# A change to a kernel

A Trainium2 kernel in Tile for eight cores. Each change is traced through the code before it is run; then its result is given, and at the end why.

## The inputs

From the reference program:

~~~python
kernel_name = 'mk_cond_resid_d2_seqx_r2_06663a'
~~~

The reference program's inputs, by name, type and shape, before any split over the cores:

~~~text
x: bfloat16 [32, 128, 512]
cond_2048: bfloat16 [32, 1024]
L0_cond_q_weight: bfloat16 [512, 512]
L0_cond_k_weight: bfloat16 [512, 512]
L0_cond_v_weight: bfloat16 [512, 512]
L0_cond_w_weight: bfloat16 [512, 512]
L0_cond_u_weight: bfloat16 [512, 512]
L1_cond_W_in: bfloat16 [2048, 512]
L1_cond_W_conv: bfloat16 [1024, 1, 4]
L1_cond_b_conv: bfloat16 [1024]
L1_cond_ln_g: bfloat16 [1024]
L1_cond_ln_b: bfloat16 [1024]
L1_cond_W_xproj: bfloat16 [48, 1024]
L1_cond_W_dt: bfloat16 [16, 16]
L1_cond_b_dt: bfloat16 [16]
L1_cond_A_log: bfloat16 [16]
L1_cond_D: bfloat16 [1024]
L1_cond_W_out: bfloat16 [512, 1024]
~~~

## The kernel

This version passes the check below.

~~~python
from concourse import mybir, bass
from concourse.dve_ops import TENSOR_ADD_SAT
dt = mybir.dt
ALU = mybir.AluOpType
AF = mybir.ActivationFunctionType
AX = mybir.AxisListType
BF, F32, F16, I32 = dt.bfloat16, dt.float32, dt.float16, dt.int32
ET = mybir.EngineType
P = 128
B = 4
T = 128
NTOK = B * T
CH = 16
NCH = T // CH
TL = 32
NM = T // TL
NT = TL * B
def input_shard_spec():
    d8 = ("core_a", "core_b", "hbm")
    return {"x": (d8, None, None), "cond_2048": (d8, None)}
def kernel(tc, ins, outs):
    nc = tc.nc
    out = outs[0]
    sb_cm = tc.sbuf_pool(name="sb", bufs=1)
    ps_cm = tc.psum_pool(name="ps", bufs=1)
    with sb_cm as sb, ps_cm as ps, nc.allow_low_precision(reason="0/1 masks, max rounded to bf16"):
        cur = [sb]
        def S(shape, d, name, tag=None, bufs=1):
            return cur[0].tile(shape, d, name=name, tag=tag or name, bufs=bufs)
        cnt = [0]
        ROT = ["mm", "w", "mm", "y", "mm", "w", "mm", "y"]
        NB = {"mm": 4, "w": 2, "y": 2}
        def PS(shape, d=F32, tag=None):
            if tag is None:
                tag = ROT[cnt[0] % 8]
                cnt[0] += 1
            return ps.tile(shape, d, name="ps_" + tag, tag=tag, bufs=NB[tag])
        mm = nc.tensor.matmul
        V, G, A = nc.vector, nc.gpsimd, nc.scalar
        ms = tc.manual_schedule(engines={ET.PE, ET.Activation, ET.DVE, ET.Pool})
        ms.__enter__()
        A.preload_act_table_set("natural_log_exp_and_others")
        cnd = S([P, 1024], BF, "cnd")
        WT = {"w": S([P, 4, 512], BF, "WTw")}
        WinT = S([P, 4, 2048], BF, "WinT")
        WxT = S([P, 8, 48], BF, "WxT")
        WoT = S([P, 8, 512], BF, "WoT")
        vecr = S([P, P], BF, "vecr")
        wxdt = S([16, 1024], BF, "wxdt")
        wcn = S([8, 512], BF, "wcn")
        outT = S([P, 4, T, B], BF, "outT")
        tu2 = S([P, 4, T, B], BF, "tu2")
        V.memset(vecr[:], 0.0)
        l0 = tc.sbuf_pool(name="l0", bufs=1)
        lp = l0.__enter__()
        x_sb = lp.tile([P, B, 512], BF, name="x_sb")
        cn4 = lp.tile([B, 1024], BF, name="cn4")
        nc.sync.dma_start(out=cn4[:], in_=ins["cond_2048"][:, :])
        nc.sync.dma_start(out=x_sb[:], in_=ins["x"].rearrange("b t h -> t b h"))
        for k in ("q", "k", "v", "u", "w"):
            if k != "w":
                WT[k] = lp.tile([P, 4, 512], BF, name="WT" + k)
            nc.sync.dma_start_transpose(out=WT[k][:], in_=ins[f"L0_cond_{k}_weight"][:, :])
        for i, k in enumerate(("ln_g", "ln_b", "D", "b_conv")):
            nc.sync.dma_start(out=vecr[8 * i:8 * i + 8, :], in_=ins["L1_cond_" + k].rearrange("(j p) -> j p", p=P))
        nc.sync.dma_start(out=vecr[32:33, 0:16], in_=ins["L1_cond_A_log"].rearrange("(a d) -> a d", a=1))
        nc.sync.dma_start(out=vecr[33:34, 0:16], in_=ins["L1_cond_b_dt"].rearrange("(a d) -> a d", a=1))
        nc.sync.dma_start(out=vecr[64:80, 0:16], in_=ins["L1_cond_W_dt"][:, :])
        nc.sync.dma_start(out=wxdt[:], in_=ins["L1_cond_W_xproj"][32:48, :])
        nc.sync.dma_start(out=wcn[:], in_=ins["L1_cond_W_conv"].rearrange("(j p) o k -> j (p o k)", p=P))
        nc.sync.dma_start_transpose(out=WinT[:], in_=ins["L1_cond_W_in"][:, :])
        nc.sync.dma_start_transpose(out=WxT[:], in_=ins["L1_cond_W_xproj"][:, :])
        nc.sync.dma_start_transpose(out=WoT[:], in_=ins["L1_cond_W_out"][:, :])
        onesf = S([P, P], F32, "onesf")
        V.memset(onesf[:], 1.0)
        V.memset(cnd[:], 0.0)
        identf = S([P, P], F32, "identf")
        G.affine_select(out=identf[:], in_=onesf[:], pattern=[[-1, P]], base=0, channel_multiplier=1,
                        compare_op=ALU.is_equal, fill=0.0)
        ident = S([P, P], BF, "ident")
        V.tensor_copy(ident[:], identf[:])
        V.tensor_copy(cnd[0:B, :], cn4[:])
        onesm = S([P, P], BF, "onesm")
        V.memset(onesm[:], 1.0 / 1024)
        m8 = S([P, 2, 4], BF, "m8")
        tmask = S([P, CH], F32, "tmask")
        pair = S([P, 2, 64], F32, "pair")
        selc = S([P, 4], BF, "selc")
        sel = S([P, 4, P], BF, "sel")
        rep = S([16, 8, 16], BF, "rep")
        m32 = S([P, 32], F32, "m32")
        one1 = S([1, 1], F32, "one1")
        V.memset(one1[:], 1.0)
        bias2 = S([P, 1024], BF, "bias2")
        G.memset(bias2[:], 0.0)
        hot = S([P, B], BF, "hot")
        phalf = S([P, 2], F32, "phalf")
        V.memset(phalf[:], 0.5)
        negm = []
        for b in range(B):
            n = S([P, 4, 32], BF, f"negm{b}")
            V.memset(n[:], 0.0)
            negm.append(n)
        V.tensor_reduce(selc[:], identf[:].rearrange("p (j r) -> p r j", j=4)[:, 0:4, :], axis=AX.X, op=ALU.add)
        V.tensor_reduce(m8[:], identf[:].rearrange("p (b h d) -> p h b d", b=4, h=2), axis=AX.X, op=ALU.add)
        V.tensor_reduce(tmask[:], identf[:].rearrange("p (h t b) -> p t h b", h=2, b=4), axis=AX.XY, op=ALU.add)
        for h in range(2):
            V.tensor_reduce(pair[:, h, :], identf[:].rearrange("p (h n) -> p n h", h=2), axis=AX.X, op=ALU.add)
        V.tensor_reduce(m32[:], identf[:].rearrange("p (b n) -> p n b", b=4), axis=AX.X, op=ALU.add)
        G.tensor_copy(sel[:], selc[:].unsqueeze(2).to_broadcast([P, 4, P]))
        V.tensor_tensor(hot[:], ident[:, 0:B], ident[:, 4:5].to_broadcast([P, B]), op=ALU.add)
        G.tensor_copy(rep[:], ident[0:16, 0:16].unsqueeze(1).to_broadcast([16, 8, 16]))
        cur[0] = lp
        xn0T = S([P, 4, B, T], BF, "xn0T")
        xT = S([P, 4, T, B], BF, "xT")
        mv0 = S([P, B, 2], F32, "mv0")
        sq = {}
        pcT = PS([P, 8, B])
        for j in range(8):
            mm(pcT[:, j, :], cnd[:, 128 * j:128 * j + 128], ident[:, 0:B], start=True, stop=True)
        s2 = S([P, 8, B], BF, "s2")
        A.activation(s2[:], pcT[:], AF.Square)
        cTa = sb.tile([P, 8, B], F32, name="cTa")
        A.copy(cTa[:], pcT[:])
        xs = []
        cbs = []
        for b in range(B):
            pc = PS([P, 512])
            mm(pc[:], ident[:, b:b + 1].to_broadcast([P, P]), cnd[:, 0:512], start=True, stop=True)
            cb = S([P, 512], BF, "cb", bufs=4)
            A.copy(cb[:], pc[:])
            cbs.append(cb)
        st0 = []
        for b in range(B):
            x_ = S([P, 512], BF, f"xs{b}")
            (V if b < 2 else G).tensor_tensor(x_[:], x_sb[:, b, :], cbs[b][:], op=ALU.mult)
            xs.append(x_)
            st0.append(S([P, 6], F32, "st0", bufs=4))
            if b > 0:
                V.bn_stats(st0[b - 1][:], xs[b - 1][:])
        V.bn_stats(st0[3][:], xs[3][:])
        for b in range(B):
            V.bn_aggr(mv0[:, b, :], st0[b][:])
        ve0 = S([P, B], F32, "ve0")
        V.tensor_scalar_add(ve0[:], mv0[:, :, 1], 1e-5)
        def square(k, e):
            g_ = k in ("u", "w")
            sq[k] = S([P, 4, 512], BF, "sq" + k, tag="sqg" if g_ else "sqw", bufs=2 if g_ else 3)
            if e is A:
                A.activation(sq[k][:], WT[k][:], AF.Square)
            else:
                e.tensor_tensor(sq[k][:], WT[k][:], WT[k][:], op=ALU.mult)
        for b in range(B):
            pt = PS([P, 4, P], BF)
            for j in range(4):
                nc.tensor.transpose(pt[:, j, :], x_sb[:, b, 128 * j:128 * j + 128], ident[:])
            A.copy(xT[:, :, :, b], pt[:])
        ln0 = S([P, B], F32, "ln0")
        A.activation(ln0[:], ve0[:], AF.Ln)
        rs0 = S([P, B], F32, "rs0")
        A.activation(rs0[:], ln0[:], AF.Exp, scale=-0.5)
        square("k", A)
        def warm(n, cols=512):
            p = PS([P, 512])
            for _ in range(n):
                mm(p[:, 0:cols], ident[:], cnd[:, 0:cols], start=True, stop=True)
        warm(8)
        xn0s = []
        for b in range(B):
            xn0 = S([P, 512], BF, "xn0", bufs=4)
            V.tensor_scalar(xn0[:], xs[b][:], mv0[:, b, 0:1], rs0[:, b:b + 1], op0=ALU.subtract, op1=ALU.mult)
            xn0s.append(xn0)
        for b in range(B):
            pt = PS([P, 4, P], BF)
            for j in range(4):
                nc.tensor.transpose(pt[:, j, :], xn0s[b][:, 128 * j:128 * j + 128], ident[:])
            if b % 2 == 1:
                A.copy(xn0T[:, :, b, :], pt[:])
            else:
                V.tensor_copy(xn0T[:, :, b, :], pt[:])
        square("q", V)
        square("v", A)
        square("u", G)
        square("w", G)
        dcs = {}
        def dcoef_mm(ks):
            pd = PS([P, len(ks), 4, B])
            for i, k in enumerate(ks):
                o0 = 0 if k in ("q", "k", "v") else 4
                for ob in range(4):
                    for j in range(4):
                        mm(pd[:, i, ob, :], sq[k][:, j, 128 * ob:128 * ob + 128], s2[:, o0 + j, :], start=(j == 0), stop=(j == 3))
            return pd
        def dcoef_ev(ks, nm, pd):
            n = len(ks)
            de = S([P, n, 4, B], F32, "de" + nm)
            V.tensor_scalar_add(de[:], pd[:], 1e-8)
            dl = S([P, n, 4, B], F32, "dl" + nm)
            A.activation(dl[:], de[:], AF.Ln)
            dd = sb.tile([P, n, 4, B], F32, name="dd" + nm)
            A.activation(dd[:], dl[:], AF.Exp, scale=-0.5)
            for i, k in enumerate(ks):
                dcs[k] = dd[:, i]
        qT = S([P, 4, B, T], BF, "qT")
        kT = S([P, 4, B, T], BF, "kT")
        vsT = S([P, 4, T, B], BF, "vsT")
        vaug = S([P, B, 16, 33], BF, "vaug")
        G.memset(vaug[:, :, :, 32:33], 1.0)
        dqk = S([P, 4, B], F32, "dqk")
        sv = S([P, 4, B], F32, "sv")
        def proj(k, ob):
            p = PS([P, B, T])
            for j in range(4):
                mm(p[:], WT[k][:, j, 128 * ob:128 * ob + 128], xn0T[:, j, :, :], start=(j == 0), stop=(j == 3))
            return p
        for ob in range(4):
            pk_ = proj("k", ob)
            pq_ = proj("q", ob)
            if ob == 0:
                pd = dcoef_mm(("q", "k"))
                dcoef_ev(("q", "k"), "qk", pd)
                V.scalar_tensor_tensor(dqk[:], dcs["q"], 32.0 ** -0.5, dcs["k"], op0=ALU.mult, op1=ALU.mult)
            if ob == 2:
                pd = dcoef_mm(("v",))
                dcoef_ev(("v",), "v", pd)
                V.tensor_tensor(sv[:], dcs["v"], cTa[:, 4:8, :], op=ALU.mult)
            A.copy(kT[:, ob, :, :], pk_[:])
            V.tensor_tensor(qT[:, ob, :, :], pq_[:], dqk[:, ob, :].unsqueeze(2).to_broadcast([P, B, T]), op=ALU.mult)
        def smax(b, j):
            p = PS([P, 4, P])
            for i in range(4):
                mm(p[:, i, :], qT[32 * j:32 * j + 32, i, b, :], kT[32 * j:32 * j + 32, i, b, :], start=True, stop=True)
            V.tensor_reduce(negm[b][:, j, 0:4], p[:], axis=AX.X, op=ALU.max, negate=True)
        nmTs = {}
        def nmt(b):
            pn = PS([P, P], BF)
            nc.tensor.transpose(pn[:], negm[b][:].rearrange("p j r -> p (j r)"), ident[:])
            nmT = S([P, P], BF, "nmT", bufs=2)
            A.copy(nmT[:], pn[:])
            nmTs[b] = nmT
        for ob in range(4):
            p = proj("v", ob)
            smax(0, ob)
            smax(1, ob)
            for b in range(B):
                A.activation(vsT[:, ob, :, b], p[:, b, :], AF.Copy, scale=sv[:, ob, b:b + 1])
        nmt(0)
        cur[0] = sb
        pv = PS([P, P], BF)
        nc.tensor.transpose(pv[:], vecr[:], ident[:])
        vecb = S([P, 80], BF, "vecb")
        A.copy(vecb[:], pv[:, 0:80])
        pwc = PS([P, 4, 8], BF)
        for k in range(4):
            nc.tensor.transpose(pwc[:, k, :], wcn[:, :].rearrange("j (p k) -> j k p", k=4)[:, k, :], ident[0:8, 0:8])
        wconv = S([P, 4, 8], BF, "wconv")
        A.copy(wconv[:], pwc[:])
        pab = PS([P, 2])
        mm(pab[:], rep[:].rearrange("p a b -> p (a b)"), vecb[0:16, 32:34], start=True, stop=True)
        ab = S([P, 2], F32, "ab")
        A.copy(ab[:], pab[:])
        swt = S([P, 8], F32, "swt")
        V.tensor_reduce(swt[:], wconv[:].rearrange("p k j -> p j k"), axis=AX.X, op=ALU.add)
        bt2 = S([P, 8, 5], BF, "bt2")
        V.tensor_tensor(bt2[:, :, 0:4], cTa[:], swt[:].unsqueeze(2).to_broadcast([P, 8, B]), op=ALU.mult)
        V.tensor_copy(bt2[:, :, 4], vecb[:, 24:32])
        pb2 = PS([P, 1024], BF)
        for j in range(8):
            nc.tensor.transpose(pb2[0:5, 128 * j:128 * j + 128], bt2[:, j, :], ident[:])
        A.copy(bias2[0:5, :], pb2[0:5, :])
        dcv = S([P, 8, 4, P], BF, "dcv")
        for j in range(8):
            G.tensor_tensor(dcv[:, j, :, :], ident[:].unsqueeze(1).to_broadcast([P, 4, P]),
                            wconv[:, :, j].unsqueeze(2).to_broadcast([P, 4, P]), op=ALU.mult)
        dgm = S([P, 8, P], BF, "dgm")
        G.tensor_tensor(dgm[:], ident[:].unsqueeze(1).to_broadcast([P, 8, P]),
                        vecb[:, 0:8].unsqueeze(2).to_broadcast([P, 8, P]), op=ALU.mult)
        bbc = S([P, 512], BF, "bbc")
        dbc = S([P, 512], BF, "dbc")
        def rowbc(tl, r0):
            p = PS([P, 512])
            for h in range(2):
                for jj in range(4):
                    rr = r0 + 4 * h + jj
                    mm(p[64 * h:64 * h + 64, 128 * jj:128 * jj + 128], ident[:, rr:rr + 1].to_broadcast([P, 64]), vecr[:], start=True, stop=True)
            A.copy(tl[:], p[:])
        wr = S([P, 8, 3, 2, 16], BF, "wr")
        wg = S([P, 8, 3, 2, 16], BF, "wg")
        wg4 = S([P, 8, 3, 4, 32], BF, "wg4")
        def wprep():
            pw = PS([P, 8, 16])
            for j in range(8):
                mm(pw[:, j, :], wxdt[:, 128 * j:128 * j + 128], vecb[0:16, 64:80], start=True, stop=True)
            for h in range(2):
                for q in range(2):
                    G.tensor_copy(wr[:, :, q, h, :], WxT[:, :, 16 * q:16 * q + 16])
                A.copy(wr[:, :, 2, h, :], pw[:])
            G.tensor_tensor(wg[:].rearrange("p a q h d -> p a (q h d)"), wr[:].rearrange("p a q h d -> p a (q h d)"),
                            vecb[:, 0:8].unsqueeze(2).to_broadcast([P, 8, 96]), op=ALU.mult)
            for j in range(8):
                G.tensor_copy(wg4[:, j], wg[:, j].rearrange("p q h d -> p q (h d)").unsqueeze(2).to_broadcast([P, 3, 4, 32]))
        cst = S([P, 4], F32, "cst")
        acol = S([P, 1], F32, "acol")
        def cprep():
            pk = PS([P, 3, 32])
            for j in range(8):
                mm(pk[:], vecb[:, 8 + j:9 + j].to_broadcast([P, P]), wr[:, j, :, :, :].rearrange("p q h d -> p (q h d)"), start=(j == 0), stop=(j == 7))
            pkm = S([P, 3, 32], F32, "pkm")
            V.tensor_tensor(pkm[:], pk[:], m32[:].unsqueeze(1).to_broadcast([P, 3, 32]), op=ALU.mult)
            V.tensor_reduce(cst[:, 0:3], pkm[:], axis=AX.X, op=ALU.add)
            V.tensor_tensor(cst[:, 3:4], cst[:, 2:3], ab[:, 1:2], op=ALU.add)
        cur[0] = lp
        cur[0] = sb
        wprep()
        cur[0] = lp
        for b in range(B):
            pt = PS([P, 16, 32], BF)
            for ob in range(4):
                nc.tensor.transpose(pt[:, 4 * ob:4 * ob + 4, :].rearrange("p a d -> p (a d)"), vsT[:, ob, :, b], ident[:])
            A.copy(vaug[:, b, :, 0:32], pt[:])
        def upart(ob):
            p = PS([P, T, B])
            for j in range(4):
                mm(p[:], WT["u"][:, j, 128 * ob:128 * ob + 128], vsT[:, j, :, :], start=(j == 0), stop=(j == 3))
            tu = S([P, T, B], BF, "tu", bufs=2)
            A.copy(tu[:], p[:])
            tv = S([P, T, B], BF, "tv", bufs=2)
            G.tensor_tensor(tv[:], tu[:], dcs["u"][:, ob, :].unsqueeze(1).to_broadcast([P, T, B]), op=ALU.mult)
            G.tensor_tensor(tu2[:, ob, :, :], tv[:], xT[:, ob, :, :], op=ALU.add)
        def attn(b, j):
            nmT = nmTs[b]
            p = PS([P, 4, P])
            r = slice(32 * j, 32 * j + 32)
            for i in range(4):
                mm(p[:, i, :], sel[r, i, :], nmT[r, :], start=True, stop=False)
                mm(p[:, i, :], kT[r, i, b, :], qT[r, i, b, :], start=False, stop=True)
            pT = S([P, 4, P], BF, "pT", bufs=8)
            A.activation(pT[:], p[:], AF.Exp)
            return pT
        aos = {}
        dcoef_ev(("u", "w"), "uw", dcoef_mm(("u", "w")))
        def av(b, pts):
            pos = [PS([P, 8, 33]), PS([P, 8, 33])]
            for j in range(4):
                for i in range(4):
                    h = 4 * i + j
                    mm(pos[h // 8][:, h % 8, :], pts[j][:, i, :], vaug[:, b, h, :], start=True, stop=True)
            ao = S([P, 16, 32], BF, "ao", bufs=2)
            rd = S([P, 16], F32, "rd", bufs=2)
            for hh in range(2):
                V.reciprocal(rd[:, 8 * hh:8 * hh + 8], pos[hh][:, :, 32])
            for hh in range(2):
                V.tensor_tensor(ao[:, 8 * hh:8 * hh + 8, :], pos[hh][:, :, 0:32],
                                rd[:, 8 * hh:8 * hh + 8].unsqueeze(2).to_broadcast([P, 8, 32]), op=ALU.mult)
            aos[b] = ao
        def aot(b):
            ao = aos[b]
            pt = PS([P, 4, P], BF)
            for ob in range(4):
                nc.tensor.transpose(pt[:, ob, :], ao[:, 4 * ob:4 * ob + 4, :].rearrange("p a d -> p (a d)"), ident[:])
            A.copy(outT[:, :, :, b], pt[:])
        for b in range(B):
            if b + 1 < B:
                nmt(b + 1)
            pts = []
            for j in range(4):
                pts.append(attn(b, j))
                if b + 2 < B:
                    smax(b + 2, j)
            if b > 0:
                aot(b - 1)
            upart(b)
            av(b, pts)
        cur[0] = sb
        rowbc(bbc, 8)
        rowbc(dbc, 16)
        warm(2)
        aot(B - 1)
        cprep()
        cur[0] = lp
        dcw = dcs["w"]
        l0.__exit__(None, None, None)
        l1 = tc.sbuf_pool(name="l1", bufs=1, reuse_waits="tile")
        cur[0] = l1.__enter__()
        A.preload_act_table_set("silu_and_others")
        A.activation(acol[:], ab[:, 0:1], AF.Tanh)
        G.tensor_scalar_mul(acol[:], acol[:], -0.01)
        x1T = S([P, 4, T, B], BF, "x1T")
        xr = S([P, 8, 3 + T, B], BF, "xr")
        for t in range(3):
            A.mul(xr[:, :, t, :], cTa[:], -1.0)
        zer = S([P, TL], F32, "zer")
        G.memset(zer[:], 0.0)
        Pc = S([P, T], F32, "Pc")
        bnd = S([P, 2, T], F32, "bnd")
        xcs = {}
        data = {}
        def rsq(e, v, y, t, n):
            e.tensor_scalar(y.bitcast(I32), v.bitcast(I32), -0.5, 1597463007.0, op0=ALU.mult, op1=ALU.add)
            for _ in range(2):
                if e is V:
                    V.scalar_tensor_tensor(t, y, -0.5, y, op0=ALU.mult, op1=ALU.mult)
                    V.tensor_tensor(t, t, v, op=ALU.mult)
                    V.scalar_tensor_tensor(y, t, 1.5, y, op0=ALU.add, op1=ALU.mult)
                else:
                    e.tensor_tensor(t, y, y, op=ALU.mult)
                    e.tensor_tensor(t, t, v, op=ALU.mult)
                    e.tensor_scalar(t, t, -0.5, 1.5, op0=ALU.mult, op1=ALU.add)
                    e.tensor_tensor(y, y, t, op=ALU.mult)
        def front_a(m, split=False):
            E1 = V if m == 0 else G
            ts = slice(TL * m, TL * m + TL)
            p = PS([P, 4, TL, B], tag="mm")
            n = 0
            for ob in range(4):
                for j in range(4):
                    mm(p[:, ob, :, :], WT["w"][:, j, 128 * ob:128 * ob + 128], outT[:, j, ts, :], start=(j == 0), stop=(j == 3))
                    n += 1
                    if n % 6 == 0:
                        yield 600
            yield 400
            if m == 0:
                warm(6)
            tw = S([P, 4, TL, B], BF, "tw", bufs=1)
            V.tensor_tensor(tw[:], p[:], dcw.unsqueeze(2).to_broadcast([P, 4, TL, B]), op=ALU.mult)
            E1.tensor_tensor(x1T[:, :, ts, :], tw[:], tu2[:, :, ts, :], op=ALU.add)
            yield 3
            for gq in range(2):
                p = PS([P, 4, TL, B], tag="mm")
                n = 0
                for jj in range(4):
                    j = 4 * gq + jj
                    for i in range(4):
                        mm(p[:, jj, :, :], WinT[:, i, 128 * j:128 * j + 128], x1T[:, i, ts, :], start=(i == 0), stop=(i == 3))
                    n += 4
                    if jj in (0, 2):
                        yield 400 * (1 + jj // 2)
                if split:
                    yield 0
                A.copy(xr[:, 4 * gq:4 * gq + 4, 3 + TL * m:3 + TL * m + TL, :], p[:])
                yield 400
            yield 1
            xc = S([P, 8, TL, B], BF, "xc", bufs=2)
            xcs[m] = xc
            for gq in range(2):
                p = PS([P, 4, TL, B], tag="mm")
                n = 0
                for jj in range(4):
                    j = 4 * gq + jj
                    for k in range(4):
                        mm(p[:, jj, :, :], dcv[:, j, k, :], xr[:, j, TL * m + k:TL * m + k + TL, :], start=(k == 0), stop=False)
                    mm(p[:, jj, :, :], bias2[:, 128 * j:128 * j + 128], hot[:].unsqueeze(1).to_broadcast([P, TL, B]), start=False, stop=True)
                    n += 5
                    if jj in (0, 2):
                        yield 500 * (1 + jj // 2)
                if split:
                    yield 0
                A.activation(xc[:, 4 * gq:4 * gq + 4, :, :], p[:], AF.Silu)
                yield 500
        def front_b(m):
            first = m == 0
            E1 = V if first else G
            ts = slice(TL * m, TL * m + TL)
            xc = xcs[m]
            p = PS([P, TL, B], tag="mm")
            for j in range(8):
                mm(p[:], onesm[:], xc[:, j, :, :], start=(j == 0), stop=(j == 7))
            mu = S([P, NT], BF, "mu", bufs=2)
            A.copy(mu[:], p[:].rearrange("p t b -> p (t b)"))
            yield 800
            xcc = S([P, 8, TL, B], BF, "xcc", bufs=2)
            xsq = S([P, 8, TL, B], BF, "xsq", bufs=2)
            for hh in range(2):
                js = slice(4 * hh, 4 * hh + 4)
                E1.tensor_tensor(xcc[:, js].rearrange("p a t b -> p a (t b)"), xc[:, js].rearrange("p a t b -> p a (t b)"),
                                 mu[:].unsqueeze(1).to_broadcast([P, 4, NT]), op=ALU.subtract)
            yield 2
            A.activation(xsq[:, 0:4], xcc[:, 0:4], AF.Square)
            yield 1
            A.activation(xsq[:, 4:8], xcc[:, 4:8], AF.Square)
            yield 1
            pvr = PS([P, TL, B], tag="mm")
            for j in range(8):
                mm(pvr[:], onesm[:], xsq[:, j, :, :], start=(j == 0), stop=(j == 7))
            vv = S([P, 34], F32, "vv", bufs=2)
            vrow = S([1, NT], F32, "vrow", bufs=2)
            A.copy(vrow[:], pvr[0:1].rearrange("p t b -> p (t b)"))
            for b in range(B):
                r = slice(32 * b, 32 * b + 32)
                A.copy(vv[r, 0:32], pvr[r, :, b])
            yield 800
            pT4 = PS([P, 3, TL, B], tag="mm")
            for q in range(3):
                for j in range(8):
                    mm(pT4[:, q], wg4[:, j, q].rearrange("p b n -> p (b n)"), xcc[:, j, :, :], start=(j == 0), stop=(j == 7))
                    if j == 7:
                        yield 800
                if q == 0:
                    prow = PS([P, 2], tag="mm")
                    for c in range(2):
                        for h in range(2):
                            mm(prow[64 * h:64 * h + 64, c:c + 1], vrow[:, 64 * c:64 * c + 64], one1[:], start=True, stop=True)
                    A.copy(vv[:, 32:34], prow[:])
                    E1.tensor_scalar_add(vv[:], vv[:], 1e-5)
                    rs = S([P, 34], F32, "rs", bufs=2)
                    tn = S([P, 34], F32, "tn", bufs=2)
                    rsq(E1, vv[:], rs[:], tn[:], 34)
            tB = S([P, 3, TL], F32, "tB", bufs=2)
            for b in range(B):
                r = slice(32 * b, 32 * b + 32)
                A.copy(tB[r, :, :], pT4[r, 0:3, :, b])
            X2 = S([P, 2, 512], BF, "X2", bufs=2)
            XD = S([P, 2, 512], BF, "XD", bufs=2)
            ss = S([P, 2], F32, "ss", bufs=2)
            px = []
            for c in range(2):
                p = PS([P, 512], tag="mm")
                px.append(p)
                for h in range(2):
                    for j in range(4):
                        mm(p[64 * h:64 * h + 64, 128 * j:128 * j + 128],
                           xcc[:, 4 * h + j, CH * c:CH * c + CH, :].rearrange("p t b -> p (t b)"), dgm[:, 4 * h + j, :], start=True, stop=True)
                if c == 0:
                    tb2 = S([P, 3, TL], F32, "tb2", bufs=2)
                    E1.tensor_tensor(tb2[:], tB[:], rs[:, 0:32].unsqueeze(1).to_broadcast([P, 3, TL]), op=ALU.mult)
                yield 800
            yield 1
            for c in range(2):
                if first:
                    V.scalar_tensor_tensor(X2[:, c, :], px[c][:], rs[:, 32 + c:33 + c], bbc[:], op0=ALU.mult, op1=ALU.add)
                else:
                    xa = S([P, 512], BF, "xa", bufs=2)
                    A.activation(xa[:], px[c][:], AF.Copy, scale=rs[:, 32 + c:33 + c])
                    G.tensor_tensor(X2[:, c, :], xa[:], bbc[:], op=ALU.add)
                if c == 0:
                    th = S([P, TL], F32, "th", bufs=2)
                    A.activation(th[:], tb2[:, 2, :], AF.Tanh, bias=cst[:, 3:4])
                    ad = S([P, TL], F32, "ad", bufs=2)
                    E1.tensor_scalar(ad[:], th[:], acol[:], 1.0, op0=ALU.mult, op1=ALU.add)
                yield 0
            yield 1
            for c in range(2):
                junk = S([P, 512], BF, "junk", bufs=1)
                A.activation(junk[:], X2[:, c, :], AF.Square, accum_out=ss[:, c:c + 1])
            V.tensor_tensor_scan(Pc[:, ts], ad[:], zer[:], 1.0 if first else Pc[:, TL * m - 1:TL * m], op0=ALU.mult, op1=ALU.add)
            yield 0
            iP = S([P, TL], F32, "iP", bufs=2)
            V.reciprocal(iP[:], Pc[:, ts])
            yield 0
            A.mul(bnd[:, 0, ts], iP[:], 10.0)
            A.mul(bnd[:, 1, ts], iP[:], -10.0)
            bdT = S([P, TL], BF, "bdT", bufs=2)
            V.scalar_tensor_tensor(bdT[:], tb2[:, 0, :], cst[:, 0:1], iP[:], op0=ALU.add, op1=ALU.mult)
            bdx = S([P, 2, 2, CH, B], BF, "bdx", bufs=2)
            for h in range(2):
                E1.tensor_tensor(bdx[:, :, h, :, :], bdT[:].rearrange("p (c t) -> p c t", c=2).unsqueeze(3).to_broadcast([P, 2, CH, B]),
                                 m8[:, h, :].unsqueeze(1).unsqueeze(1).to_broadcast([P, 2, CH, B]), op=ALU.mult)
            yield 0
            pss = PS([P, 2], tag="mm")
            mm(pss[:], pair[:].rearrange("p h n -> p (h n)"), ss[:], start=True, stop=True)
            nv = S([P, 2], F32, "nv", bufs=2)
            V.tensor_scalar_min(nv[:], pss[:], 1.0)
            nrm = S([P, 2], F32, "nrm", bufs=2)
            G.tensor_tensor(nrm[:], nv[:], phalf[:], op=ALU.pow)
            tmn = S([P, 2, CH], F32, "tmn", bufs=2)
            E1.tensor_tensor(tmn[:], tmask[:].unsqueeze(1).to_broadcast([P, 2, CH]),
                             nrm[:].unsqueeze(2).to_broadcast([P, 2, CH]), op=ALU.mult)
            yield 0
            cTt = S([P, TL], BF, "cTt", bufs=2)
            V.scalar_tensor_tensor(cTt[:], tb2[:, 1, :], cst[:, 1:2], Pc[:, ts], op0=ALU.add, op1=ALU.mult)
            Cm = S([P, TL, 2, 4], BF, "Cm", bufs=2)
            G.tensor_tensor(Cm[:].rearrange("p t a b -> p t (a b)"), cTt[:].unsqueeze(2).to_broadcast([P, TL, 8]),
                            m8[:].rearrange("p a b -> p (a b)").unsqueeze(1).to_broadcast([P, TL, 8]), op=ALU.mult)
            for c in range(2):
                G.tensor_tensor(XD[:, c, :], X2[:, c, :], dbc[:], op=ALU.mult)
            data[m] = (X2, XD, bdx, Cm, tmn)
        sgs = {}
        def gate(m):
            sg = S([P, 8, TL, B], BF, "sg", bufs=2)
            sgs[m] = sg
            ts = slice(TL * m, TL * m + TL)
            for gq in range(2):
                p = PS([P, 4, TL, B], tag="mm")
                for jj in range(4):
                    j = 4 * gq + jj
                    for i in range(4):
                        mm(p[:, jj, :, :], WinT[:, i, 1024 + 128 * j:1024 + 128 * j + 128], x1T[:, i, ts, :], start=(i == 0), stop=(i == 3))
                    yield 400
                A.activation(sg[:, 4 * gq:4 * gq + 4], p[:], AF.Silu)
        y2s = {}
        def gating(c, py, last):
            m, ci = c // 2, c % 2
            if ci == 0:
                y2s[m] = S([P, 8, TL, B], BF, "y2T", bufs=2)
            y2 = y2s[m]
            tl = slice(CH * ci, CH * ci + CH)
            if last:
                for h in range(2):
                    V.tensor_tensor(y2[:, 4 * h:4 * h + 4, tl, :], py[:, :, :, h, :], sgs[m][:, 4 * h:4 * h + 4, tl, :], op=ALU.mult)
            else:
                ys = S([P, 4, CH, 2, B], BF, "ys", bufs=2)
                A.copy(ys[:], py[:])
                for h in range(2):
                    G.tensor_tensor(y2[:, 4 * h:4 * h + 4, tl, :], ys[:, :, :, h, :], sgs[m][:, 4 * h:4 * h + 4, tl, :], op=ALU.mult)
        def gather(ob, rec, dsts, engs):
            with tc.collective(replica_groups=[list(range(8))], shared_outs=[rec[:]], sems=1) as cc:
                (rsem,) = cc.sems
                n = cc.remote_dma_broadcast_einops(rec[:], ob[:], remote_sem=rsem, repeat="R p f -> S p R f")
                cc.wait_inc(rsem, n, acquire=[rec[:]])
            for (dst, src), e in zip(dsts, engs):
                e.dma_start(out=dst, in_=src)
        def outp(m):
            ts = slice(TL * m, TL * m + TL)
            y2 = y2s[m]
            p = PS([P, 512], tag="mm")
            for j in range(4):
                mm(p[:, 128 * j:128 * j + 128], x1T[:, j, ts, :].rearrange("p t b -> p (t b)"), ident[:],
                   start=(j == 0), stop=False, skip_group_check=True)
            yield 400
            for j in range(8):
                mm(p[:], y2[:, j, :, :].rearrange("p t b -> p (t b)"), WoT[:, j, :], start=False, stop=(j == 7), skip_group_check=True)
                if j % 2 == 1:
                    yield 800
            ob = S([P, 512], BF, "ob", bufs=2)
            A.copy(ob[:], p[:])
            rec = S([P, 8, 512], BF, "rec", bufs=2)
            gather(ob, rec, [(out[b:b + 29:4, ts, :].rearrange("r t f -> t r f"), rec[b:b + 125:4]) for b in range(B)],
                   [nc.sync] * 4)
            yield 0
        def outh(c):
            m, ci = c // 2, c % 2
            ts = slice(CH * c, CH * c + CH)
            tl = slice(CH * ci, CH * ci + CH)
            y2 = y2s[m]
            p = PS([64, 512], tag="mm")
            for j in range(4):
                mm(p[:, 128 * j:128 * j + 128], x1T[:, j, ts, :].rearrange("p t b -> p (t b)"), ident[:],
                   start=(j == 0), stop=False, skip_group_check=True)
            yield 400
            for j in range(8):
                mm(p[:], y2[:, j, tl, :].rearrange("p t b -> p (t b)"), WoT[:, j, :],
                   start=False, stop=(j == 7), skip_group_check=True)
                if j % 2 == 1:
                    yield 800
            ob = S([64, 512], BF, "obh", bufs=2)
            A.copy(ob[:], p[:])
            rec = S([64, 8, 512], BF, "rech", bufs=2)
            gather(ob, rec, [(out[b:b + 29:4, ts, :].rearrange("r t f -> t r f"), rec[b:b + 61:4]) for b in range(B)],
                   [nc.sync, nc.scalar if c == NCH - 1 else nc.sync] * 2)
            yield 0
        gs = {-1: S([P, 512], F16, "g", bufs=6)}
        G.memset(gs[-1][:], 0.0)
        jk = S([P, 1], F32, "jk")
        LHs, plrs, ws, pys = {}, {}, {}, {}
        LA = 6
        def lh(tt):
            c, t = tt // CH, tt % CH
            X2, XD, bdx, Cm, tmn = data[c // 2]
            if t == 0:
                plr = PS([P, P], tag="mm")
                mm(plr[:], bdx[:, c % 2].rearrange("p h t b -> p (h t b)"), ident[:], start=True, stop=True)
                pl = S([P, P], BF, "plr", bufs=2)
                A.copy(pl[:], plr[:])
                plrs[c] = pl
            if t % 4 == 0:
                LHs[tt // 4] = S([P, 4, P], BF, "LH", bufs=4)
            A.activation(LHs[tt // 4][:, t % 4, :], plrs[c][:], AF.Copy, scale=tmn[:, c % 2, t:t + 1])
        def wmm(tt, warm=False):
            c = tt // CH
            w = PS([P, 512], tag="w")
            if warm:
                mm(w[:, 0:320], ident[:], data[c // 2][0][:, c % 2, 0:320], start=True, stop=True)
            mm(w[:], LHs[tt // 4][:, tt % 4, :], data[c // 2][0][:, c % 2, :], start=True, stop=True)
            ws[tt] = w
        def ymm(tt):
            c, t = tt // CH, tt % CH
            Cm = data[c // 2][3]
            py = pys[c]
            for q in range(4):
                mm(py[:, q, t, :, :], gs[tt][:, 128 * q:128 * q + 128],
                   Cm[:, tt % TL, :, :], start=False, stop=(t == CH - 1), skip_group_check=True)
        def pyinit(c):
            X2, XD, bdx, Cm, tmn = data[c // 2]
            py = PS([P, 4, CH, 2, B], tag="y")
            for h in range(2):
                for q in range(4):
                    mm(py[:, q, :, h, :], XD[:, c % 2, 128 * q:128 * q + 128],
                       ident[:, 64 * h:64 * h + 64].rearrange("p (t b) -> p t b", b=B),
                       start=(h == 0 and q == 0), stop=False, skip_group_check=True)
            pys[c] = py
        def chain(*gens):
            for gq in gens:
                yield from gq
        class Bg:
            def __init__(self, gen):
                self.g, self.wait, self.done, self.cost = gen, 0, False, 0
            def step(self):
                try:
                    v = next(self.g)
                    self.wait, self.cost = v % 100, v // 100
                except StopIteration:
                    self.done = True
            def drain(self):
                while not self.done:
                    self.step()
        Bg(front_a(0)).drain()
        fb, fa = Bg(front_b(0)), Bg(front_a(1, True))
        def run(g, n):
            for _ in range(n):
                g.step()
        run(fb, 1)
        run(fa, 3)
        run(fb, 1)
        run(fa, 1)
        run(fb, 8)
        run(fa, 3)
        run(fb, 5)
        run(fa, 4)
        run(fb, 2)
        run(fa, 1)
        run(fb, 2)
        lh(0)
        run(fa, 4)
        for tt in range(1, LA):
            lh(tt)
        wmm(0)
        pyinit(0)
        run(fa, 4)
        fa.drain()
        assert fb.done
        credit = 0
        ter = []
        idle = False
        for tt in range(T):
            m, c, t = tt // TL, tt // CH, tt % CH
            st = tt % TL
            if st == 0:
                if m > 0:
                    pri.drain()
                    ter.append(Bg(outp(m - 1)))
                pri = Bg(front_b(m + 1) if m + 1 < NM else iter(()))
                sec = Bg(chain(*([front_a(m + 2)] if m + 2 < NM else []), gate(m)))
                gated = False
            if st == TL - LA:
                pri.drain()
            if tt + LA < T:
                lh(tt + LA)
            if tt + 1 < T:
                wmm(tt + 1, warm=idle)
            if tt > 0:
                ymm(tt - 1)
            if t == 0 and c > 0:
                pyinit(c)
            w = ws[tt]
            V.tensor_copy(jk[:], w[:, 0:1])
            gs[tt] = S([P, 512], F16, "g", bufs=6)
            V.custom_op(TENSOR_ADD_SAT, out=gs[tt][:], in0=gs[tt - 1][:], in1=w[:], s0=bnd[:, 0, tt:tt + 1], s1=bnd[:, 1, tt:tt + 1])
            if st == 0 and m > 0:
                gating(c - 1, pys[c - 1], False)
            credit = min(credit + 7, 10)
            idle = True
            if pri.wait > 0:
                pri.wait -= 1
            elif not pri.done:
                pri.step()
                credit -= pri.cost
                idle = idle and pri.cost == 0
            if sec.wait > 0:
                sec.wait -= 1
            else:
                while credit > 0 and not sec.done and sec.wait == 0:
                    sec.step()
                    credit -= sec.cost
                    idle = False
            if st > 3:
                while credit > 0 and ter:
                    ter[0].step()
                    credit -= ter[0].cost
                    idle = False
                    if ter[0].done:
                        ter.pop(0)
            if not gated and (st == TL - 2 or (sec.done and st > CH)):
                sec.drain()
                gating(c - 1, pys[c - 1], False)
                gated = True
                if m == NM - 1:
                    ter.append(Bg(outh(NCH - 2)))
        while ter:
            ter.pop(0).drain()
        fin = Bg(outh(NCH - 1))
        fin.step()
        ymm(T - 1)
        gating(NCH - 1, pys[NCH - 1], True)
        fin.drain()
        l1.__exit__(None, None, None)
        ms.__exit__(None, None, None)
~~~

## The check

Each version is built for the chip and then run in the instruction-level simulator with its race detector on. The run must end, and the outputs must be finite and agree with the reference within bounds. A version can fail by a data race, a semaphore race, a deadlock, NaN or inf, wrong values, a read of memory that it has not written, or a refusal by the build. The simulator fills memory that was never written with NaN and refuses most reads of bytes that still belong to an earlier tile. Tile gives a tile its slot at its first write; tiles of one tag take their slots in the order in which the code first writes them, while other ready work may be reordered; a deadlock over slots is found when the kernel is built. The race detector takes semaphore waits and drains, with what follows from them, as order. Queue order serves between TensorE's matmuls and transposes, except in the row-tile case below; on another engine it does not order a compute instruction's write after an earlier compute instruction's read, whatever the distance. It also counts as data races, when nothing orders them, two engines on one PSUM bank and 32-partition quadrant, reads included; two matmuls from different row tiles of one tiling mode into one bank and quadrant; and two Pool instructions in which different Q7 cores both read or both write the same 16 partitions, the cores being counted from each operand's start partition. A wait on an engine's compute instruction covers its earlier compute instructions. Most reads of SBUF or PSUM bytes last written under another tensor's name are refused, padding included.

## Change 1, to the kernel above

~~~diff
--- before.py
+++ after.py
@@ -159,7 +159,7 @@
         A.activation(ln0[:], ve0[:], AF.Ln)
         rs0 = S([P, B], F32, "rs0")
         A.activation(rs0[:], ln0[:], AF.Exp, scale=-0.5)
-        square("k", A)
+        square("k", G)
         def warm(n, cols=512):
             p = PS([P, 512])
             for _ in range(n):
@@ -220,6 +220,29 @@
                 pd = dcoef_mm(("q", "k"))
                 dcoef_ev(("q", "k"), "qk", pd)
                 V.scalar_tensor_tensor(dqk[:], dcs["q"], 32.0 ** -0.5, dcs["k"], op0=ALU.mult, op1=ALU.mult)
+            if ob == 1:
+                cur[0] = sb
+                pv = PS([P, P], BF)
+                nc.tensor.transpose(pv[:], vecr[:], ident[:])
+                vecb = S([P, 80], BF, "vecb")
+                A.copy(vecb[:], pv[:, 0:80])
+                pwc = PS([P, 4, 8], BF)
+                for k in range(4):
+                    nc.tensor.transpose(pwc[:, k, :], wcn[:, :].rearrange("j (p k) -> j k p", k=4)[:, k, :], ident[0:8, 0:8])
+                wconv = S([P, 4, 8], BF, "wconv")
+                A.copy(wconv[:], pwc[:])
+                pab = PS([P, 2])
+                mm(pab[:], rep[:].rearrange("p a b -> p (a b)"), vecb[0:16, 32:34], start=True, stop=True)
+                ab = S([P, 2], F32, "ab")
+                A.copy(ab[:], pab[:])
+                dcv = S([P, 8, 4, P], BF, "dcv")
+                for j in range(8):
+                    G.tensor_tensor(dcv[:, j, :, :], ident[:].unsqueeze(1).to_broadcast([P, 4, P]),
+                                    wconv[:, :, j].unsqueeze(2).to_broadcast([P, 4, P]), op=ALU.mult)
+                dgm = S([P, 8, P], BF, "dgm")
+                G.tensor_tensor(dgm[:], ident[:].unsqueeze(1).to_broadcast([P, 8, P]),
+                                vecb[:, 0:8].unsqueeze(2).to_broadcast([P, 8, P]), op=ALU.mult)
+                cur[0] = lp
             if ob == 2:
                 pd = dcoef_mm(("v",))
                 dcoef_ev(("v",), "v", pd)
@@ -245,36 +268,17 @@
             for b in range(B):
                 A.activation(vsT[:, ob, :, b], p[:, b, :], AF.Copy, scale=sv[:, ob, b:b + 1])
         nmt(0)
+        def bprep():
+            swt = S([P, 8], F32, "swt")
+            V.tensor_reduce(swt[:], wconv[:].rearrange("p k j -> p j k"), axis=AX.X, op=ALU.add)
+            bt2 = S([P, 8, 5], BF, "bt2")
+            V.tensor_tensor(bt2[:, :, 0:4], cTa[:], swt[:].unsqueeze(2).to_broadcast([P, 8, B]), op=ALU.mult)
+            V.tensor_copy(bt2[:, :, 4], vecb[:, 24:32])
+            pb2 = PS([P, 1024], BF)
+            for j in range(8):
+                nc.tensor.transpose(pb2[0:5, 128 * j:128 * j + 128], bt2[:, j, :], ident[:])
+            A.copy(bias2[0:5, :], pb2[0:5, :])
         cur[0] = sb
-        pv = PS([P, P], BF)
-        nc.tensor.transpose(pv[:], vecr[:], ident[:])
-        vecb = S([P, 80], BF, "vecb")
-        A.copy(vecb[:], pv[:, 0:80])
-        pwc = PS([P, 4, 8], BF)
-        for k in range(4):
-            nc.tensor.transpose(pwc[:, k, :], wcn[:, :].rearrange("j (p k) -> j k p", k=4)[:, k, :], ident[0:8, 0:8])
-        wconv = S([P, 4, 8], BF, "wconv")
-        A.copy(wconv[:], pwc[:])
-        pab = PS([P, 2])
-        mm(pab[:], rep[:].rearrange("p a b -> p (a b)"), vecb[0:16, 32:34], start=True, stop=True)
-        ab = S([P, 2], F32, "ab")
-        A.copy(ab[:], pab[:])
-        swt = S([P, 8], F32, "swt")
-        V.tensor_reduce(swt[:], wconv[:].rearrange("p k j -> p j k"), axis=AX.X, op=ALU.add)
-        bt2 = S([P, 8, 5], BF, "bt2")
-        V.tensor_tensor(bt2[:, :, 0:4], cTa[:], swt[:].unsqueeze(2).to_broadcast([P, 8, B]), op=ALU.mult)
-        V.tensor_copy(bt2[:, :, 4], vecb[:, 24:32])
-        pb2 = PS([P, 1024], BF)
-        for j in range(8):
-            nc.tensor.transpose(pb2[0:5, 128 * j:128 * j + 128], bt2[:, j, :], ident[:])
-        A.copy(bias2[0:5, :], pb2[0:5, :])
-        dcv = S([P, 8, 4, P], BF, "dcv")
-        for j in range(8):
-            G.tensor_tensor(dcv[:, j, :, :], ident[:].unsqueeze(1).to_broadcast([P, 4, P]),
-                            wconv[:, :, j].unsqueeze(2).to_broadcast([P, 4, P]), op=ALU.mult)
-        dgm = S([P, 8, P], BF, "dgm")
-        G.tensor_tensor(dgm[:], ident[:].unsqueeze(1).to_broadcast([P, 8, P]),
-                        vecb[:, 0:8].unsqueeze(2).to_broadcast([P, 8, P]), op=ALU.mult)
         bbc = S([P, 512], BF, "bbc")
         dbc = S([P, 512], BF, "dbc")
         def rowbc(tl, r0):
@@ -322,10 +326,14 @@
             p = PS([P, T, B])
             for j in range(4):
                 mm(p[:], WT["u"][:, j, 128 * ob:128 * ob + 128], vsT[:, j, :, :], start=(j == 0), stop=(j == 3))
-            tu = S([P, T, B], BF, "tu", bufs=2)
-            A.copy(tu[:], p[:])
             tv = S([P, T, B], BF, "tv", bufs=2)
-            G.tensor_tensor(tv[:], tu[:], dcs["u"][:, ob, :].unsqueeze(1).to_broadcast([P, T, B]), op=ALU.mult)
+            ub = dcs["u"][:, ob, :].unsqueeze(1).to_broadcast([P, T, B])
+            if ob < 2:
+                tu = S([P, T, B], BF, "tu", bufs=2)
+                A.copy(tu[:], p[:])
+                G.tensor_tensor(tv[:], tu[:], ub, op=ALU.mult)
+            else:
+                V.tensor_tensor(tv[:], p[:], ub, op=ALU.mult)
             G.tensor_tensor(tu2[:, ob, :, :], tv[:], xT[:, ob, :, :], op=ALU.add)
         def attn(b, j):
             nmT = nmTs[b]
@@ -369,8 +377,16 @@
                     smax(b + 2, j)
             if b > 0:
                 aot(b - 1)
-            upart(b)
+            if b == 0:
+                upart(0)
+                upart(1)
+            elif b < 3:
+                upart(b + 1)
             av(b, pts)
+            if b == 0:
+                cur[0] = sb
+                bprep()
+                cur[0] = lp
         cur[0] = sb
         rowbc(bbc, 8)
         rowbc(dbc, 16)
@@ -640,8 +656,7 @@
             for j in range(8):
                 mm(p[:], y2[:, j, tl, :].rearrange("p t b -> p (t b)"), WoT[:, j, :],
                    start=False, stop=(j == 7), skip_group_check=True)
-                if j % 2 == 1:
-                    yield 800
+                yield 700
             ob = S([64, 512], BF, "obh", bufs=2)
             A.copy(ob[:], p[:])
             rec = S([64, 8, 512], BF, "rech", bufs=2)
@@ -724,7 +739,6 @@
         for tt in range(1, LA):
             lh(tt)
         wmm(0)
-        pyinit(0)
         run(fa, 4)
         fa.drain()
         assert fb.done
@@ -749,7 +763,7 @@
                 wmm(tt + 1, warm=idle)
             if tt > 0:
                 ymm(tt - 1)
-            if t == 0 and c > 0:
+            if t == 0:
                 pyinit(c)
             w = ws[tt]
             V.tensor_copy(jk[:], w[:, 0:1])
@@ -789,6 +803,9 @@
             ter.pop(0).drain()
         fin = Bg(outh(NCH - 1))
         fin.step()
+        pw_ = PS([P, 512], tag="mm")
+        for _ in range(4):
+            mm(pw_[:], ident[:], data[NM - 1][0][:, 1, :], start=True, stop=True)
         ymm(T - 1)
         gating(NCH - 1, pys[NCH - 1], True)
         fin.drain()
~~~

### Trace

Step 1. The hunks, in order.
- `square("k", A)` becomes `square("k", G)`: the writer of `sq["k"]` (tag `sqw`, 3 bufs) changes.
- An `if ob == 1` block in the q/k loop now holds `pv`, `vecb`, `pwc`, `wconv`, `pab`, `ab`, `dcv` and `dgm`. It takes three untagged PSUM tiles and switches `cur` to `sb` and back to `lp`.
- `swt`, `bt2`, `pb2` and the `bias2[0:5]` copy become `bprep()`, and the old block goes.
- `upart`: for `ob` 2 and 3, `tv` is written by `V` straight from PSUM. `tu` stays for 0 and 1.
- Loop over `b`: uparts are spread 0,1 / 2 / 3 / none, and `bprep()` follows `av(0)`.
- `outh` yields 700 after every `j`.
- `pyinit(0)` moves into the main loop at tt=0.
- After `fin.step()`, four matmuls go into a new `pw_` (tag `mm`).

Step 2. `square("k", G)`. `e is A` is false, so the branch is `e.tensor_tensor(sq[k][:], WT[k][:], WT[k][:], op=ALU.mult)`. All operands are SBUF bf16 starting at partition 0, so Pool is legal and each Q7 core stays on its own 16 partitions. `sqw` has 3 bufs for k, q and v, so no slot is reused. The reader `dcoef_mm(("q","k"))` comes later in program order and is a tracked dependency. The following Pool squares for u and w use `sqg` with 2 bufs. Nothing here.

Step 3. Do the three new PSUM tiles at `ob == 1` starve the ring while `pk_` and `pq_` are live? `ROT` has period 8 with mm four times, w twice and y twice, matching `NB`. An untagged tile therefore finds a free slot of its tag at the latest once the tile eight calls before, and those before it, are released. Counting: `pcT` 0; `pc` 1-4; `pt` 5-8; `warm` 9; `pt` 10-13; `pk_`,`pq_` 14,15; `pd` 16; ob=1 `pk_` 17 (w) and `pq_` 18 (mm); `pv` 19 (y); `pwc` 20 (mm); `pab` 21 (w). `pab` needs call 13 released, which its copy to `xn0T` does. `pv` needs 11 and `pwc` needs 12, both copied out.
Next, ob=2: `pk_` 22 has a slot at the latest once 14 is released, copied at the end of ob=0. `pq_` 23 has one at the latest once 15 is released, `pd` 24 once 16 is (read by `V.tensor_scalar_add`), and 25 once 17 is, whose `A.copy(kT...)` stands after the block at ob=1. Every wait points backward in program order, so no cycle arises.

Step 4. Are the block's inputs written before it? `vecr` is memset and DMA-filled, `wcn` is DMA-filled, and `rep` is copied by `G` from `ident`. All are in `sb`, written far above under the same names. `vecb[0:16, 32:34]` feeds `pab` after `A.copy(vecb[:], pv[:, 0:80])`. `dcv` reads `wconv` and `dgm` reads `vecb[:, 0:8]`, both already written. The inner loops rebind `k` and `j` only, and `ob` survives. `dcoef_mm` and `proj` have their own locals, so the rebinding is harmless.

Step 5. Pools. Before the block `cur[0]` is `lp`, and the last line restores it. The block's tiles were in `sb` before and still are. `bprep` runs with `cur[0] = sb`, so `swt` and `bt2` stay in `sb` too. The set of tiles per pool is unchanged, with the same shapes and tags, so no growth in space follows.

Step 6. Is `bias2` complete before its read? `G.memset(bias2[:], 0.0)` is early; `bprep` copies rows 0-4 after `av(0)`; the readers are the `bias2` matmuls in `front_a`, after the whole `b` loop. `bt2[:, :, 0:4]` and `bt2[:, :, 4]` cover all five columns before the transposes. `pb2` is 1024 bf16, one 2 KiB bank, and only rows 0:5 are read, which are the rows written. `wconv`, `vecb` and `cTa` exist by then. The copy's predecessor on `bias2` is a Pool write, and Tile tracks that pair.

Step 7. `upart` on `V`. `V.tensor_tensor(tv[:], p[:], ub, op=ALU.mult)` has one PSUM input and one SBUF float32 broadcast, with a bf16 SBUF output. The Trainium skill's PSUM page allows VectorE one tensor input from PSUM, so the operand set is legal. `dcs["u"]` comes from `dcoef_ev(("u", "w"), ...)`, above the loop. The arithmetic drops only one bf16 rounding.
Slots of `tv` (2 bufs): ob 0 and 1 are written by `G`, and ob 2 by `V` into ob 0's slot after `G` read it into `tu2[:, 0]`. Writer and reader are on different engines, so the release becomes a semaphore wait. That `G` read waits only on earlier work, so `V` cannot be caught in a loop.

Step 8. Coverage of `tu2`: b=0 gives ob 0,1; b=1 gives upart(2); b=2 gives upart(3); b=3 none. All four are written once. `vsT` and `xT` are complete earlier. PSUM in this loop: `nmt`, `attn`, `smax`, `aot` and `upart` each consume their tile on issue, and `av` holds two, so slot reuse still looks backward only. `bprep` adds one tile, read at once.

Step 9. Row tiles: `smax` and `attn` put each `j` in its own PSUM tile, and each such tile has an ACT or DVE reader before its bank is reused. The shift of the ring in the loops therefore leaves a wait between different row tiles in one bank. The reader-less `warm(8)` is call 9 and its bank goes to call 17, a 128-row matmul as before. The moved block takes three untagged tiles and `bprep` one; the old block took four, so `warm(2)` keeps its count.

Step 10. `pyinit(0)`. At tt=0 the order is lh(6), wmm(1), no `ymm`, then `pyinit(0)` under `if t == 0`. The first use is `ymm(0)` at tt=1, which reads `pys[0]`. At tt=16, `ymm(15)` goes to `pys[0]` before `pyinit(1)`, as before. The `y` tag holds 2; chunk 2 at tt=32 needs `pys[0]` read by `gating(0)`, called at st > 16 of m=0. The starting matmul (h=0, q=0) still comes before all others in that bank.

Step 11. `outh` at 700: values give cost 7, wait 0. Only the interleave and the number of `warm=idle` filler matmuls in `wmm` change. The generator holds one `mm` tile. By the time it is queued, `sec.drain()` has finished `gate(3)`, and the last `plr` is made by lh(112) at tt=106 (st=10), before the queueing at st > 16. `while ter` drains any rest.

Step 12. `pw_`. `fin.step()` opens the last `outh` tile and leaves its group unfinished. Does `pw_` clear its bits? `pw_` is another of four `mm` banks, and a start clears only its own bank, so the open group is safe. The slot's earlier owner was read out. `data[3][0]` is `X2`, 2 bufs, and m=3 is the last, so [:,1,:] is still live with 512 bf16 columns. `pw_` is never read, and no later `mm` tile needs its slot.

Step 13. No place failed. The riskiest new access is the DVE read of `upart`'s PSUM tile into a `tv` slot last read by Pool; the tracked release through `G.tensor_tensor(tu2[:, ob, :, :], tv[:], ...)` closes it. The next riskiest is `pw_` beside an open group, closed by the four-slot `mm` tag. The expectation is a run that ends with correct values.

Verdict before the run: it passes the check (chance of passing: 92 in 100).

### Result

The version passed the check.

## Why change 1 passed

A near version deadlocked:

~~~text
concourse.bass_interp.DeadlockException: Deadlock detected!
Core 0, ins I-1088, BassTilePoolBoundary (release boundary of pool l0) from kernel.py::397 deadlocked waiting for instruction I-1300, InstMatmult from kernel.py::510 to complete in instruction I-1088
Core 0, ins I-1088, BassTilePoolBoundary (release boundary of pool l0) from kernel.py::397 deadlocked waiting for instruction I-1275, InstMatmult from kernel.py::510 to complete in instruction I-1088
Core 0, ins I-1088, BassTilePoolBoundary (release boundary of pool l0) from kernel.py::397 deadlocked waiting for instruction I-1402, InstTensorScalarPtr from kernel.py::585 to complete in instruction I-1088
[cut]
~~~

From that version to this one:

~~~diff
--- before.py
+++ after.py
@@ -279,4 +279,5 @@
                 nc.tensor.transpose(pb2[0:5, 128 * j:128 * j + 128], bt2[:, j, :], ident[:])
             A.copy(bias2[0:5, :], pb2[0:5, :])
+        cur[0] = sb
         bbc = S([P, 512], BF, "bbc")
         dbc = S([P, 512], BF, "dbc")
@@ -326,8 +327,8 @@
             for j in range(4):
                 mm(p[:], WT["u"][:, j, 128 * ob:128 * ob + 128], vsT[:, j, :, :], start=(j == 0), stop=(j == 3))
-            tu = S([P, T, B], BF, "tu", bufs=2)
             tv = S([P, T, B], BF, "tv", bufs=2)
             ub = dcs["u"][:, ob, :].unsqueeze(1).to_broadcast([P, T, B])
             if ob < 2:
+                tu = S([P, T, B], BF, "tu", bufs=2)
                 A.copy(tu[:], p[:])
                 G.tensor_tensor(tv[:], tu[:], ub, op=ALU.mult)
~~~

The place that could most easily have broken is the pool holding the tiles made after `bprep`. The moved block ends with `cur[0] = lp`, so from there `S` allocates in `l0`. The surviving `cur[0] = sb` before `bbc = S([P, 512], BF, "bbc")` puts `bbc`, `dbc`, `wr`, `wg`, `wg4`, `cst` and `acol` into `sb`.

The near version lacks that line. Those tiles then belong to `l0`, which `l0.__exit__(None, None, None)` closes before `front_b` reads `wg4`, `cst`, `acol` and `bbc`. The later `cur[0] = sb` before `wprep()` comes too late, since these pools were chosen at the `S` calls.

The message fits: I-1088, "release boundary of pool l0", waits for two InstMatmult and an InstTensorScalarPtr, all with later ids. The message names no tile, but its line numbers do: counted in the near version, line 397 is the exit of `l0`, line 510 is the `wg4` matmul into `pT4`, and line 585 is the `V.scalar_tensor_tensor` into `cTt`, which reads `cst[:, 1:2]`. The other edit, the move of `tu`, touches none of these tiles. The boundary waits for every user of its tiles, while those users also need tiles of `l1`, the pool opened after the exit on `l0`'s bytes, whose tiles wait for the users of `l0`'s tiles on their own bytes, so neither can proceed. That the boundary waits for its users comes from the message. Here `l0` has no such user after its exit.

On a chip. No chip run of this version is shown, and a pass in the simulator leaves that open.

The trace in hindsight. The forecast was right. Step 5 came nearest to the decisive point: it noted that the block's last line restores `lp`, and concluded that "The set of tiles per pool is unchanged". That is true, but it tracked only the moved tiles and those of `bprep`. It did not name the `cur[0] = sb` that follows `bprep`, nor the tiles from `bbc` to `acol` that are read after `l0` exits. The result settles, for the simulator, step 3's ring count (`pab` at call 21 reusing call 13), step 7's `tv` slot reuse and step 12's `pw_` beside an open group.

To carry over. When a block that switches the current pool is moved, follow the switch variable to each later allocation, and check that no tile placed in the short-lived pool is read after that pool's exit.
